# A change to a kernel

A Trainium2 kernel in raw Bass. Each change is traced through the code before it is run; then its result is given, and at the end why.

## The inputs

From the reference program:

~~~python
kernel_name = 'mk_conv_preact_d4_conv_nchw16_r4_534e66'
~~~

The reference program's inputs, by name, type and shape:

~~~text
x: float32 [8, 16, 32, 32]
L0_conv_W: float32 [4, 4, 48, 48, 3, 3]
L0_conv_b: float32 [4, 4, 48]
L1_conv_K: float32 [3, 3, 16, 16]
L3_conv_W: float32 [4, 4, 48, 48, 3, 3]
L3_conv_b: float32 [4, 4, 48]
~~~

## The kernel

This version passes the check below.

~~~python
from contextlib import ExitStack
import numpy as np
import concourse.bass as bass
from concourse import mybir
F32 = mybir.dt.float32
F16 = mybir.dt.float16
ALU = mybir.AluOpType
ACT = mybir.ActivationFunctionType
AX = mybir.AxisListType
COLS, ROWS = 4, 4
N_GRID = COLS * ROWS
C = 16
RIGHT, UP, DOWN = range(3)
IMAGES, SIDE = 8, 32
HALVES = 2
NI = IMAGES // HALVES
PAIRS = SIDE // 2
PITCH = SIDE + 2
STORED = PAIRS + 1
PIX = PAIRS * SIDE
Q = 2 * C
TAPS = 6
W_SCALE = 256.0
GN_EPS = 1e-05
BANKS = 8
T_RING = 4
W_RING = 6
RAW_RING = 3
COPIED_BY = {
    (0, 0): ("dve", "dve", "act"),
    (0, 1): ("dve", "act", "sp"),
    (0, 2): ("dve", "act", "sp"),
    (3, 0): ("dve", ("act", "act", "dve", "dve")),
    (3, 1): ("dve", ("act", "act", "dve", "dve")),
    (3, 2): ("dve", ("act", "act", "dve", "dve")),
}
ENTRY_SHARE = 3
NOT_PACKED = ((1, 0), (1, 1), (3, 1), (3, 2))
COPIED_COLS = (0, COLS - 1)
ORDER = sorted(((c, r) for c in range(COLS) for r in range(ROWS)), key=lambda cr: (2 * cr[0] + cr[1], cr[0]))
def streams_in(c, r):
    if c == 0:
        return [DOWN]
    return [RIGHT] + [UP] * (r < ROWS - 1) + [DOWN] * (r > 0)
def streams_out(c, r):
    if c == COLS - 1:
        return [RIGHT] if r == ROWS - 1 else [DOWN]
    return [RIGHT] + [UP] * (r > 0) + [DOWN] * (r < ROWS - 1)
def copied(c, r):
    return [DOWN] if c in COPIED_COLS and DOWN in streams_out(c, r) else []
def copied_by(c, r, n, t):
    who = COPIED_BY[c, r][n]
    return who if isinstance(who, str) else who[t]
def target(c, r, stream):
    return {RIGHT: (c + 1, r), UP: (c + 1, r - 1), DOWN: (c, r + 1)}[stream]
ONE, TWO, TWO_PACKED, THREE, THREE_PACKED = range(5)
def scheme(c, r):
    plain = (c, r) in NOT_PACKED
    return {1: ONE, 2: TWO if plain else TWO_PACKED, 3: THREE if plain else THREE_PACKED}[len(streams_in(c, r))]
def places(c, r, stream):
    ins = streams_in(c, r)
    i = ins.index(stream)
    if len(ins) == 1:
        return [(0, 0, 0), (1, 1, 0), (0, 2, 0)]
    if len(ins) == 2:
        return [(0, i, 0), (1, 2 + i, 0)]
    return [(0, i, 0), (1, i, 1)]
def products(how):
    def taps(rows, plane, first):
        return [(rows, plane, tap % 2, tap // 2, first + tap) for tap in range(TAPS)]
    if how == ONE:
        return taps(3 * Q, 0, 0)
    if how == TWO:
        return taps(4 * Q, 0, 0) + taps(2 * Q, 0, TAPS)
    if how == TWO_PACKED:
        return taps(4 * Q, 0, 0) + [(4 * Q, 1, 0, dx, TAPS + dx) for dx in range(3)]
    if how == THREE:
        return taps(3 * Q, 0, 0) + taps(3 * Q, 1, 0) + taps(3 * Q, 0, TAPS)
    return taps(4 * Q, 0, 0) + [(3 * Q, 2, off, 0, 2 * TAPS + off) for off in range(2)] + taps(4 * Q, 1, TAPS)
WEIGHTS = {
    ONE: (3 * Q, TAPS, [(slice(2 * Q, 3 * Q), slice(0, TAPS), slice(0, TAPS))]),
    TWO: (4 * Q, TAPS, [(slice(0, 2 * Q), slice(0, TAPS), slice(TAPS, 2 * TAPS))]),
    TWO_PACKED: (4 * Q, TAPS, [(slice(2 * Q * off, 2 * Q * off + 2 * Q), slice(off, TAPS, 2), slice(TAPS, TAPS + 3))
                               for off in range(2)]),
    THREE: (3 * Q, TAPS, [(slice(0, 3 * Q), slice(0, TAPS), slice(TAPS, 2 * TAPS))]),
    THREE_PACKED: (4 * Q, 2 * TAPS + 2, [(slice(3 * Q, 4 * Q), slice(0, 2 * TAPS), slice(0, 2 * TAPS)),
                                         (slice(0, 3 * Q), slice(2 * TAPS, 2 * TAPS + 2), slice(2 * TAPS, 2 * TAPS + 2))]),
}
BLOCKS = 2 * TAPS + 2
TILES = {1: 4, 2: 2, 3: 1}
PACK_BANK = 0
PACK_FAR = 4
PACK_EARLY = 2
CONV = (-1, -1)
SETS = [("L0", c, r) for c, r in ORDER] + [("L1",) + CONV] + [("L3", c, r) for c, r in ORDER]
def set_shape(s):
    if s[0] == "L1":
        return 1, 1
    return len(streams_in(*s[1:])), len(streams_out(*s[1:]))
def scheme_of(s):
    return ONE if s[0] == "L1" else scheme(*s[1:])
def banks_of(n_out):
    return NI // TILES[n_out]
BUSY_N = 256
GROUPS = {(0, 0): 1, (0, 1): 1, (0, 2): 2}
NORM_BUSY = (10, 0, 10)
CONV_BUSY = (0, 0)
GATES_BUSY = 0
ENTRY_BUSY = (28, 0)
CELL_BUSY = {(3, 2, 0): 14, (3, 2, 1): 2, (3, 3, 0): 2, (3, 3, 1): 10}
BOTH = None
def program_order():
    first, second = ([("cell", i, b) for i in range(n, n + N_GRID) for b in range(HALVES)] for n in (0, N_GRID + 1))
    return ([("norm", 0, BOTH)] + first + [("norm", 1, BOTH)] + [("conv", N_GRID, b) for b in range(HALVES)] +
            [("norm", 2, BOTH), ("gates", 2, BOTH), ("norm", 3, BOTH)] + second)
def jobs_of(st):
    return {"norm": 2, "gates": 1, "conv": 1}.get(st[0]) or banks_of(set_shape(SETS[st[1]])[1])
def build(nc, x, weights, biases, consts, out):
    with ExitStack() as ctx:
        def sb(name, shape, dt):
            return ctx.enter_context(nc.sbuf_tensor(name, shape, dt))
        def sem(name):
            return ctx.enter_context(nc.semaphore(name))
        res = sb("res", [128, HALVES, PIX], F32)
        inp = [[sb(f"inp{b}{r}", [128, NI, 2, STORED, PITCH], F16) for r in range(ROWS)] for b in range(HALVES)]
        cell_out = [[sb(f"cell_out{b}{k}", [128, NI, 2, STORED, PITCH], F16) for k in range(2)] for b in range(HALVES)]
        normed16 = [sb(f"normed16_{b}", [128, 2, STORED, PITCH], F16) for b in range(HALVES)]
        normed = sb("normed", [128, HALVES, PIX], F32)
        zeros = sb("zeros", [128, BUSY_N], F16)
        act_out = sb("act_out", [128, T_RING, PIX], F32)
        raw = sb("raw", [128, RAW_RING, BLOCKS * 3 * Q], F32)
        w16 = sb("w16", [128, W_RING, BLOCKS * 3 * Q], F16)
        shifts = {(b, r): sb(f"shifts{b}{r}", [3 * Q, NI, STORED, SIDE], F16) for b in range(HALVES) for r in range(1, ROWS - 1)}
        bias = sb("bias", [128, 2 * COLS * ROWS], F32)
        const = sb("const", [128, 257], F32)
        averager, partner, row_mask = const[:, 0:128], const[:, 128:256], const[:, 256:257]
        stat6 = sb("stat6", [128, HALVES, 6], F32)
        own = sb("own", [128, HALVES, 2], F32)
        mean, offset, share, var4, root, inverse, better, scale = (
            sb(name, [128, HALVES], F32) for name in
            ("mean", "offset", "share", "var4", "root", "inverse", "better", "scale"))
        rowsum = sb("rowsum", [128, HALVES, SIDE], F32)
        prod = sb("prod", [128, HALVES, PIX], F32)
        gate = sb("gate", [128, HALVES, PAIRS], F32)
        bank = [ctx.enter_context(nc.psum_tensor(f"bank{i}", [128, PIX], F32)) for i in range(BANKS)]
        x_loaded = [sem(f"x_loaded{b}") for b in range(HALVES)]
        consts_loaded = sem("consts_loaded")
        raw_loaded = [sem(f"raw_loaded{i}") for i in range(RAW_RING)]
        raw_scaled = sem("raw_scaled")
        raw_high = sem("raw_high")
        low_step = sem("low_step")
        weights_ready = sem("weights_ready")
        zeroed = sem("zeroed")
        zeros_ready = sem("zeros_ready")
        sums_ready = sem("sums_ready")
        act_bank_read = sem("act_bank_read")
        dve_bank_read = sem("dve_bank_read")
        high_done = sem("high_done")
        cell_written = sem("cell_written")
        dve_step = sem("dve_step")
        stat_ready = sem("stat_ready")
        var_ready = sem("var_ready")
        root_ready = sem("root_ready")
        rowsum_ready = sem("rowsum_ready")
        high_split = sem("high_split")
        low_split = sem("low_split")
        dve_shifted = sem("dve_shifted")
        act_shifted = sem("act_shifted")
        dve_entered = sem("dve_entered")
        act_entered = sem("act_entered")
        stored = sem("stored")
        dve_shift_done = sem("dve_shift_done")
        act_shift_done = sem("act_shift_done")
        packed_early = sem("packed_early")
        packed = sem("packed")
        dve_moved = sem("dve_moved")
        act_moved = sem("act_moved")
        moved = {(b, r, s): sem(f"moved{b}_{r}_{s}") for b in range(HALVES) for r in range(ROWS) for s in range(3)}
        program = program_order()
        order = [(st, k) for st in program for k in range(jobs_of(st))]
        jobs = {st: [j for j, (o, _) in enumerate(order) if o == st] for st in program}
        emptied, counts = {}, {act_bank_read: 0, dve_bank_read: 0}
        for st in program:
            signal = act_bank_read if st[0] == "cell" else dve_bank_read
            for j in jobs[st]:
                counts[signal] += 1
                emptied[j] = (signal, counts[signal])
        norms = [st for st in program if st[0] == "norm"]
        feeds = {0: 0, 1: N_GRID, 3: N_GRID + 1}
        entries = [(i, b) for i in feeds.values() for b in range(HALVES)]
        halves = {b: [st for st in program if st[0] == "cell" and st[2] == b] for b in range(HALVES)}
        def moves(st):
            _, i, b = st
            _, c, r = SETS[i]
            outs = streams_out(c, r)
            tiles = TILES[len(outs)]
            source = cell_out[b][cell_no[st] % 2]
            each = NI // tiles
            found = []
            for s in sorted(outs, reverse=True):
                g = outs.index(s)
                tc, tr = target(c, r, s)
                if tc == COLS:
                    continue
                together = len(streams_in(tc, tr)) == 3
                for n, (part, quad, plane) in enumerate(places(tc, tr, s)[:1 if together else None]):
                    parts, planes = (slice(0, 2),) * 2 if together else (slice(part, part + 1), slice(plane, plane + 1))
                    for t in range(tiles):
                        if s in copied(c, r) and copied_by(c, r, n, t) != "sp":
                            continue
                        for par in range(2):
                            p = 128 // tiles * t + Q * g + C * par
                            d = Q * quad + C * par
                            found.append((moved[b, tr, s], source[p:p + C, 0:each, parts, 0:PAIRS],
                                          inp[b][tr][d:d + C, t * each:t * each + each, planes, par:par + PAIRS]))
            return found
        def copies(st, engine, k):
            _, i, b = st
            _, c, r = SETS[i]
            outs = streams_out(c, r)
            tiles = TILES[len(outs)]
            each = NI // tiles
            source = cell_out[b][cell_no[st] % 2]
            found = []
            for s in copied(c, r):
                tc, tr = target(c, r, s)
                for n, (part, quad, plane) in enumerate(places(tc, tr, s)):
                    for t in range(tiles):
                        if copied_by(c, r, n, t) != engine:
                            continue
                        p = 128 // tiles * t + Q * outs.index(s)
                        first = k + 1 - min(group_of(st), each)
                        to = inp[b][tr][:, t * each + first:t * each + k + 1, plane]
                        found.append(((to[Q * quad:Q * quad + Q, :, 1:STORED], source[p:p + Q, first:k + 1, part, 0:PAIRS]),
                                      (to[Q * quad:Q * quad + C], source[p:p + C, first:k + 1, part])))
            return found
        def group_of(st):
            return GROUPS.get(SETS[st[1]][1:], NI)
        copiers = {"dve": (dve_shift_done, dve_moved), "act": (act_shift_done, act_moved)}
        cells = [st for st in program if st[0] == "cell"]
        cell_no = {st: n for b in range(HALVES) for n, st in enumerate(halves[b])}
        packing = [st for st in cells if scheme(*SETS[st[1]][1:]) in (TWO_PACKED, THREE_PACKED)]
        packed_at = {}
        for st in packing:
            n, (_, c, r) = program.index(st), SETS[st[1]]
            def newest(streams):
                sources = [{RIGHT: (c - 1, r), UP: (c - 1, r + 1), DOWN: (c, r - 1)}[s] for s in streams]
                return max(m for m, o in enumerate(program[:n])
                           if o[0] == "cell" and o[2] == st[2] and SETS[o[1]][1:] in sources)
            ins = streams_in(c, r)
            if len(ins) == 3:
                at = program[max(n - PACK_EARLY, newest(ins[:2]) + 2)]
                packed_at.setdefault((at, 0), []).append(("early", st))
                ins = ins[2:]
            near = newest(ins) > n - PACK_FAR
            at = program[n - (1 if near else 2)]
            soon = DOWN in ins and DOWN in copied(c, r - 1)
            packed_at.setdefault((at, 0 if soon else min(PACK_BANK, len(jobs[at]) - 1) + 1), []).append(("late", st))
        places_of = sorted(packed_at, key=lambda a: (program.index(a[0]), a[1]))
        late = [st for place in places_of for which, st in packed_at[place] if which == "late"]
        early = [st for place in places_of for which, st in packed_at[place] if which == "early"]
        pack_no = {st: n + 1 for n, st in enumerate(late)}
        early_no = {st: n + 1 for n, st in enumerate(early)}
        copying = [st for st in cells if copied(*SETS[st[1]][1:])]
        copied_before = {st: sum(len(jobs[o]) for o in copying[:n]) for n, st in enumerate(copying)}
        totals = {}
        arrivals, left, copied_from = {}, {}, {}
        for st in cells:
            _, i, b = st
            _, c, r = SETS[i]
            if (c, r) != (0, 0):
                for s in streams_in(c, r):
                    arrivals[st, s] = []
                    if r and s in copied(c, r - 1) and s == DOWN:
                        if (b, r, s) in totals:
                            arrivals[st, s].append((moved[b, r, s], totals[b, r, s]))
                        above = next(o for o in halves[b] if SETS[o[1]] == (SETS[i][0], c, r - 1))
                        copied_from[st, s] = above
                        arrivals[st, s] += [(done, copied_before[above] + len(jobs[above])) for _, done in copiers.values()]
                    else:
                        arrivals[st, s].append((moved[b, r, s], totals[b, r, s]))
            for s in streams_out(c, r):
                tc, tr = target(c, r, s)
                n = len([m for m in moves(st) if m[0] is moved[b, tr, s]]) if tc < COLS else 0
                if n:
                    totals[b, tr, s] = totals.get((b, tr, s), 0) + 16 * n
                    left.setdefault(st, []).append((moved[b, tr, s], totals[b, tr, s]))
            if st in copied_before:
                left.setdefault(st, []).extend((done, copied_before[st] + len(jobs[st])) for _, done in copiers.values())
        def written(st):
            return emptied[jobs[st][-1]][1]
        block = ctx.enter_context(nc.Block())
        @block.sync
        def _(sp):
            def load_weights(i):
                rows, blocks, _ = WEIGHTS[scheme_of(SETS[i])]
                width = blocks * set_shape(SETS[i])[1] * Q
                if i >= RAW_RING:
                    sp.wait_ge(weights_ready, i - RAW_RING + 1)
                sp.dma_start(raw[0:rows, i % RAW_RING, 0:width], weights[i, 0:rows, 0:width]).then_inc(
                    raw_loaded[i % RAW_RING], 16)
            for b in range(HALVES):
                sp.dma_start(res[:, b, :], x[b]).then_inc(x_loaded[b], 16)
            sp.dma_start(const[:, :], consts).then_inc(consts_loaded, 16)
            sp.dma_start(bias[:, :], biases).then_inc(consts_loaded, 16)
            for i in range(RAW_RING):
                load_weights(i)
            ahead = RAW_RING
            for st in cells:
                sp.wait_ge(cell_written, written(st))
                for signal, source, to in moves(st):
                    sp.dma_start(to, source).then_inc(signal, 16)
                while st[2] == 0 and ahead < len(SETS) and ahead <= st[1] + RAW_RING:
                    load_weights(ahead)
                    ahead += 1
            for b in range(HALVES):
                sp.dma_start(out[b], res[:, b, :]).then_inc(stored, 16)
            sp.wait_ge(stored, 16 * HALVES)
        @block.gpsimd
        def _(pool):
            pool.memset(zeros[:, :], 0.0).then_inc(zeros_ready, 1)
            for b in range(HALVES):
                last = pool.memset(normed16[b][:, :, :, :], 0.0)
            last.then_inc(zeroed, 1)
            for b in range(HALVES):
                for r in range(ROWS):
                    pool.memset(inp[b][r][:, :, 0, 0:STORED:PAIRS, :], 0.0)
                    last = pool.memset(inp[b][r][:, :, 1, 0:STORED:PAIRS, :], 0.0)
            last.then_inc(zeroed, 1)
            n_lows = 0
            for i, s in enumerate(SETS):
                rows, blocks, lows = WEIGHTS[scheme_of(s)]
                m = set_shape(s)[1] * Q
                width = blocks * m
                slot = i % W_RING
                f = raw[0:rows, i % RAW_RING, 0:width]
                pool.wait_ge(raw_loaded[i % RAW_RING], 16 * (i // RAW_RING + 1))
                if i >= W_RING:
                    kind = "conv" if SETS[i - W_RING][0] == "L1" else "cell"
                    pool.wait_ge(sums_ready, jobs[kind, i - W_RING, HALVES - 1][-1] + 1)
                if i == 1:
                    pool.wait_ge(zeroed, 3)
                if i:
                    pool.wait_ge(weights_ready, i)
                pool.tensor_scalar(f, f, W_SCALE, None, ALU.mult).then_inc(raw_scaled, 1)
                pool.wait_ge(raw_scaled, i + 1)
                pool.tensor_copy(w16[0:rows, slot, 0:width], f).then_inc(raw_high, 1)
                pool.wait_ge(raw_high, i + 1)
                f, w = (v.rearrange("p (k m) -> p k m", m=m) for v in (raw[:, i % RAW_RING, 0:blocks * m],
                                                                       w16[:, slot, 0:BLOCKS * m]))
                for n, (lanes, loaded, to) in enumerate(lows):
                    if n:
                        n_lows += 1
                        low.then_inc(low_step, 1)
                        pool.wait_ge(low_step, n_lows)
                    low = pool.tensor_tensor(w[lanes, to], f[lanes, loaded], w[lanes, loaded], ALU.subtract)
                low.then_inc(weights_ready, 1)
                if i == 0:
                    pool.wait_ge(weights_ready, 1)
                    for b in range(HALVES):
                        for k in range(2):
                            for part in range(2):
                                pool.memset(cell_out[b][k][:, :, part, :, 0:PITCH:PITCH - 1], 0.0)
                                last = pool.memset(cell_out[b][k][:, :, part, PAIRS, 1:1 + SIDE], 0.0)
                    last.then_inc(zeroed, 1)
        @block.tensor
        def _(pe):
            def conv(st, k):
                _, i, b = st
                n_in, n_out = set_shape(SETS[i])
                m, tiles = n_out * Q, TILES[n_out]
                r = 0 if st[0] == "conv" else SETS[i][2]
                steps = products(scheme_of(SETS[i]))
                j = jobs[st][k]
                for n, (rows, plane, off, dx, block_no) in enumerate(steps):
                    if k == 0 and st in pack_no and plane == 1 and steps[n - 1][1] != 1:
                        pe.wait_ge(packed, pack_no[st])
                    for t in range(tiles):
                        p, image = 128 // tiles * t, t * len(jobs[st]) + k
                        source = shifts[b, r][0:rows, image] if plane == 2 else inp[b][r][0:rows, image, plane]
                        last = pe.matmul(bank[j % BANKS][p:p + m, :],
                                         w16[0:rows, i % W_RING, block_no * m:block_no * m + m],
                                         source[:, off:off + PAIRS, dx:dx + SIDE],
                                         start=n == 0, stop=n == len(steps) - 1)
                last.then_inc(sums_ready, 1)
            def still_missing(st, s, k):
                if (st, s) not in copied_from:
                    return 0
                n = len(jobs[copied_from[st, s]])
                group = min(group_of(copied_from[st, s]), n)
                needed = max(image % n for image in range(k, NI, len(jobs[st])))
                return n - group * (needed // group + 1)
            def keep_busy(j, n):
                for _ in range(n):
                    pe.matmul(bank[j % BANKS][:, 0:BUSY_N], zeros[:, 0:128], zeros[:, :], start=True, stop=True)
            pe.wait_ge(zeros_ready, 1)
            for j, (st, k) in enumerate(order):
                kind, i, b = st
                if j >= BANKS:
                    pe.wait_ge(*emptied[j - BANKS])
                if kind == "norm":
                    keep_busy(j, NORM_BUSY[0 if i == 0 else 1 if k == 0 else 2])
                elif kind == "gates":
                    keep_busy(j, GATES_BUSY)
                elif kind == "conv":
                    keep_busy(j, CONV_BUSY[b])
                elif k == 0 and (i, b) in entries:
                    keep_busy(j, ENTRY_BUSY[b])
                elif k == 0:
                    keep_busy(j, CELL_BUSY.get((SETS[i][1], SETS[i][2], b), 0))
                if j == 0:
                    pe.wait_ge(consts_loaded, 32)
                if kind == "norm":
                    pe.wait_ge(stat_ready, 2 * i + k + 1)
                    pe.matmul(bank[j % BANKS][:, 0:HALVES], averager, share[:, :] if k else own[:, :, 0],
                              start=True, stop=True).then_inc(sums_ready, 1)
                elif kind == "gates":
                    pe.wait_ge(rowsum_ready, 1)
                    pe.matmul(bank[j % BANKS][:, 0:HALVES * SIDE], partner, rowsum[:, :, :].rearrange("p b x -> p (b x)"),
                              start=True, stop=True).then_inc(sums_ready, 1)
                else:
                    if k == 0:
                        pe.wait_ge(zeroed, 2)
                        pe.wait_ge(weights_ready, i + 1)
                    if (i, b) not in entries:
                        for s in streams_in(*SETS[i][1:]):
                            for signal, count in arrivals[st, s] if k == 0 or (st, s) in copied_from else []:
                                if signal is not moved[b, SETS[i][2], s]:
                                    count -= still_missing(st, s, k)
                                pe.wait_ge(signal, count)
                        if k == 0:
                            if st in early_no:
                                pe.wait_ge(packed_early, early_no[st])
                    if (i, b) in entries:
                        n = NI * entries.index((i, b)) + TILES[set_shape(SETS[i])[1]] * (k + 1)
                        pe.wait_ge(dve_entered, n)
                        pe.wait_ge(act_entered, n)
                    conv(st, k)
        def enter(eng, copy, i, b, shifted, entered):
            n = entries.index((i, b))
            tiles = TILES[set_shape(SETS[i])[1]]
            images = [t * (NI // tiles) + k for k in range(NI // tiles) for t in range(tiles)]
            def shares(j):
                on_act = images.index(j) < ENTRY_SHARE
                if shifted is act_shifted:
                    return [(0, 2)] * on_act
                return [(0, 0), (1, 1)] + [(0, 2)] * (not on_act)
            for k in range(0, NI, tiles):
                for j in images[k:k + tiles]:
                    for part, quad in shares(j):
                        last = copy(inp[b][0][Q * quad:Q * quad + Q, j, 0, 1:STORED, :],
                                    normed16[b][Q * j:Q * j + Q, part, 0:PAIRS, :])
                last.then_inc(shifted, tiles)
                eng.wait_ge(shifted, NI * n + k + tiles)
                for j in images[k:k + tiles]:
                    for part, quad in shares(j):
                        last = copy(inp[b][0][Q * quad:Q * quad + C, j, 0, :, :],
                                    normed16[b][Q * j:Q * j + C, part, :, :])
                last.then_inc(entered, tiles)
        def copier(eng, copy, name):
            shift_done, done = copiers[name]
            def shift(st, k):
                if st in copied_before and (k + 1) % min(group_of(st), len(jobs[st])) == 0:
                    eng.wait_ge(cell_written, emptied[jobs[st][k]][1])
                    for (to, source), _ in copies(st, name, k):
                        last = copy(to, source)
                    last.then_inc(shift_done, min(group_of(st), len(jobs[st])))
            def even_rows(st, k):
                if st in copied_before and (k + 1) % min(group_of(st), len(jobs[st])) == 0:
                    eng.wait_ge(shift_done, copied_before[st] + k + 1)
                    for _, (to, source) in copies(st, name, k):
                        last = copy(to, source)
                    last.then_inc(done, min(group_of(st), len(jobs[st])))
            return shift, even_rows
        @block.scalar
        def _(act):
            shift, even_rows = copier(act, act.copy, "act")
            act.wait_ge(consts_loaded, 32)
            act.wait_ge(zeroed, 2)
            n = 0
            for st in program:
                kind, i, b = st
                if kind == "norm":
                    act.wait_ge(var_ready, i + 1)
                    act.activation(root[:, :], var4[:, :], ACT.Sqrt).then_inc(root_ready, 1)
                    if i in feeds:
                        for b in range(HALVES):
                            act.wait_ge(high_split, entries.index((feeds[i], b)) + 1)
                            enter(act, act.copy, feeds[i], b, act_shifted, act_entered)
                elif kind == "cell":
                    _, c, r = SETS[i]
                    p = 3 * Q if set_shape(SETS[i])[1] == 3 else 128
                    col = (0 if i < N_GRID else N_GRID) + c * ROWS + r
                    for k, j in enumerate(jobs[st]):
                        act.wait_ge(sums_ready, j + 1)
                        if n >= T_RING:
                            act.wait_ge(cell_written, n - T_RING + 1)
                        act.activation(act_out[0:p, n % T_RING, :], bank[j % BANKS][0:p, :], ACT.Relu,
                                       bias=bias[0:p, col:col + 1], scale=1.0 / W_SCALE).then_inc(act_bank_read, 1)
                        n += 1
                        if k > 1:
                            even_rows(st, k - 2)
                        if k:
                            shift(st, k - 1)
                    if k:
                        even_rows(st, k - 1)
                    shift(st, k)
                    even_rows(st, k)
        @block.vector
        def _(dve):
            done = [0]
            def step(ins):
                done[0] += 1
                ins.then_inc(dve_step, 1)
                dve.wait_ge(dve_step, done[0])
            def norm(st):
                n = st[1]
                mean_job, var_job = jobs[st]
                for b in range(HALVES):
                    if n == 0:
                        dve.wait_ge(x_loaded[b], 16)
                    last = dve.bn_stats(stat6[:, b, :], res[:, b, :])
                step(last)
                for b in range(HALVES):
                    last = dve.bn_aggr(own[:, b, :], stat6[:, b, :])
                last.then_inc(stat_ready, 1)
                dve.wait_ge(sums_ready, mean_job + 1)
                dve.tensor_copy(mean[:, :], bank[mean_job % BANKS][:, 0:HALVES])
                dve.tensor_tensor(offset[:, :], own[:, :, 0], bank[mean_job % BANKS][:, 0:HALVES],
                                  ALU.subtract).then_inc(dve_bank_read, 1)
                dve.wait_ge(dve_bank_read, emptied[mean_job][1])
                for b in range(HALVES):
                    last = dve.scalar_tensor_tensor(share[:, b:b + 1], offset[:, b:b + 1], offset[:, b:b + 1],
                                                    own[:, b, 1:2], ALU.mult, ALU.add)
                last.then_inc(stat_ready, 1)
                dve.wait_ge(sums_ready, var_job + 1)
                dve.tensor_scalar(var4[:, :], bank[var_job % BANKS][:, 0:HALVES], GN_EPS, 0.25,
                                  ALU.add, ALU.mult).then_inc(dve_bank_read, 1)
                dve.wait_ge(dve_bank_read, emptied[var_job][1])
                dve.sem_inc(var_ready, 1)
                dve.wait_ge(root_ready, n + 1)
                step(dve.reciprocal(inverse[:, :], root[:, :]))
                for b in range(HALVES):
                    last = dve.scalar_tensor_tensor(better[:, b:b + 1], var4[:, b:b + 1], inverse[:, b:b + 1],
                                                    root[:, b:b + 1], ALU.mult, ALU.add)
                step(last)
                step(dve.reciprocal(scale[:, :], better[:, :]))
                for b in range(HALVES):
                    ins = dve.tensor_scalar(normed[:, b, :], res[:, b, :], mean[:, b:b + 1], scale[:, b:b + 1],
                                            ALU.subtract, ALU.mult)
                    if n in feeds:
                        step(ins)
                        split(n, b)
                if n not in feeds:
                    step(ins)
            def split(n, b):
                e = entries.index((feeds[n], b)) + 1
                t = normed[:, b, :].rearrange("p (a x) -> p a x", a=PAIRS)
                high = normed16[b][:, 0, 0:PAIRS, 1:1 + SIDE]
                dve.wait_ge(zeroed, 2)
                dve.tensor_copy(high, t).then_inc(high_split, 1)
                dve.wait_ge(high_split, e)
                dve.tensor_tensor(normed16[b][:, 1, 0:PAIRS, 1:1 + SIDE], t, high, ALU.subtract).then_inc(low_split, 1)
                dve.wait_ge(low_split, e)
                enter(dve, dve.tensor_copy, feeds[n], b, dve_shifted, dve_entered)
            def conv_add(st):
                b, j = st[2], jobs[st][0]
                y = bank[j % BANKS][:, :].rearrange("p (a x) -> p a x", a=PAIRS)
                r = res[:, b, :].rearrange("p (a x) -> p a x", a=PAIRS)
                dve.wait_ge(sums_ready, j + 1)
                step(dve.scalar_tensor_tensor(r[:, 0:PAIRS - 1, 0:SIDE - 1], y[:, 0:PAIRS - 1, 0:SIDE - 1],
                                              1.0 / W_SCALE, r[:, 0:PAIRS - 1, 0:SIDE - 1], ALU.mult, ALU.add))
                dve.scalar_tensor_tensor(r[:, PAIRS - 1, 0:SIDE - 1], y[:, PAIRS - 1, 0:SIDE - 1], row_mask,
                                         r[:, PAIRS - 1, 0:SIDE - 1], ALU.mult, ALU.add).then_inc(dve_bank_read, 1)
                dve.wait_ge(dve_bank_read, emptied[j][1])
            def gates(st):
                j = jobs[st][0]
                t, pr = ([v[:, b, :].rearrange("p (a x) -> p a x", a=PAIRS) for b in range(HALVES)]
                         for v in (normed, prod))
                for b in range(HALVES):
                    last = dve.tensor_reduce(rowsum[:, b, :], t[b].rearrange("p a x -> p x a"), AX.X, ALU.add)
                last.then_inc(rowsum_ready, 1)
                dve.wait_ge(sums_ready, j + 1)
                for b in range(HALVES):
                    total = bank[j % BANKS][:, b * SIDE:b * SIDE + SIDE].unsqueeze(1).broadcast_to([128, PAIRS, SIDE])
                    last = dve.tensor_tensor(pr[b], t[b], total, ALU.mult)
                last.then_inc(dve_bank_read, 1)
                dve.wait_ge(dve_bank_read, emptied[j][1])
                for b in range(HALVES):
                    last = dve.tensor_reduce(gate[:, b, :], pr[b], AX.X, ALU.add)
                step(last)
                for b in range(HALVES):
                    dots = gate[:, b, :].unsqueeze(2).broadcast_to([128, PAIRS, SIDE])
                    last = dve.scalar_tensor_tensor(pr[b], dots, 0.0, t[b], ALU.is_gt, ALU.mult)
                step(last)
                for b in range(HALVES):
                    last = dve.tensor_tensor(res[:, b, :], res[:, b, :], prod[:, b, :], ALU.add)
                step(last)
            def pack(at, bank_no):
                for which, st in packed_at.get((at, bank_no), []):
                    _, i, b = st
                    r = SETS[i][2]
                    to = inp[b][r]
                    ins = streams_in(*SETS[i][1:])
                    waits = ins[:2] if which == "early" else ins[-1:] if len(ins) == 3 else ins
                    for s in waits:
                        for signal, count in arrivals[st, s]:
                            dve.wait_ge(signal, count)
                    if which == "early":
                        for dx in range(3):
                            dve.tensor_copy(shifts[b, r][Q * dx:Q * dx + Q], to[0:Q, :, 0, :, dx:dx + SIDE])
                        dve.tensor_copy(to[3 * Q:4 * Q, :, 0], to[Q:2 * Q, :, 0]).then_inc(packed_early, 1)
                    elif len(ins) == 3:
                        dve.tensor_copy(to[3 * Q:4 * Q, :, 1], to[2 * Q:3 * Q, :, 0]).then_inc(packed, 1)
                    else:
                        for off in range(2):
                            last = dve.tensor_copy(to[2 * Q * off:2 * Q * off + 2 * Q, :, 1, 0:PAIRS],
                                                   to[0:2 * Q, :, 0, off:off + PAIRS])
                        last.then_inc(packed, 1)
            def cell(st):
                _, i, b = st
                last_cell = SETS[i][1:] == (COLS - 1, ROWS - 1)
                p = 3 * Q if set_shape(SETS[i])[1] == 3 else 128
                n = cell_no[st]
                if n >= 2:
                    for signal, count in left.get(halves[b][n - 2], []):
                        dve.wait_ge(signal, count)
                if n < 2:
                    dve.wait_ge(zeroed, 3)
                for k, j in enumerate(jobs[st]):
                    pack(st, k)
                    m = emptied[j][1] - 1
                    t = act_out[0:p, m % T_RING, :]
                    dve.wait_ge(act_bank_read, m + 1)
                    if last_cell:
                        dve.tensor_tensor(res[:, b, :], res[:, b, :], t, ALU.add).then_inc(cell_written, 1)
                        dve.wait_ge(cell_written, m + 1)
                    else:
                        t = t.rearrange("p (a x) -> p a x", a=PAIRS)
                        high = cell_out[b][n % 2][0:p, k, 0, 0:PAIRS, 1:1 + SIDE]
                        low = cell_out[b][n % 2][0:p, k, 1, 0:PAIRS, 1:1 + SIDE]
                        dve.tensor_copy(high, t).then_inc(high_done, 1)
                        highs[0] += 1
                        if k:
                            shift(st, k - 1)
                        dve.wait_ge(high_done, highs[0])
                        dve.tensor_tensor(low, t, high, ALU.subtract).then_inc(cell_written, 1)
                    if k:
                        even_rows(st, k - 1)
                shift(st, k)
                pack(st, len(jobs[st]))
                even_rows(st, k)
            highs = [0]
            shift, even_rows = copier(dve, dve.tensor_copy, "dve")
            for st in program:
                if st[0] == "norm":
                    norm(st)
                elif st[0] == "gates":
                    gates(st)
                elif st[0] == "conv":
                    conv_add(st)
                else:
                    cell(st)
    return nc
def to_lanes(x):
    v = x.reshape(HALVES, NI, C, PAIRS, 2, SIDE).transpose(0, 1, 4, 2, 3, 5)
    return np.ascontiguousarray(v.reshape(HALVES, 128, PIX))
def from_lanes(v):
    v = v.reshape(HALVES, NI, 2, C, PAIRS, SIDE).transpose(0, 1, 3, 4, 2, 5)
    return np.ascontiguousarray(v.reshape(IMAGES, C, SIDE, SIDE))
def weight_set(w, outs, how):
    n_in = w.shape[1] // C
    v = np.zeros((n_in, 2, C, 3, 2, len(outs), 2, C), w.dtype)
    for g, o in enumerate(outs):
        part = w[o * C:o * C + C].reshape(C, n_in, C, 3, 3)
        for off in range(2):
            for p_in in range(2):
                for p_out in range(2):
                    ky = 2 * off - p_in - p_out + 1
                    if 0 <= ky < 3:
                        v[:, p_in, :, :, off, g, p_out, :] = part[:, :, :, ky, :].transpose(1, 2, 3, 0)
    m = len(outs) * Q
    v = v.reshape(n_in * Q, TAPS * m)
    if how == THREE_PACKED:
        a = np.concatenate([v, v[Q:2 * Q]])
        b = np.concatenate([v, v[2 * Q:3 * Q]])
        shifts = v[0:Q].reshape(Q, 3, 2 * m).transpose(1, 0, 2).reshape(3 * Q, 2 * m)
        c = np.concatenate([shifts, np.zeros((Q, 2 * m), w.dtype)])
        return np.concatenate([a, b, c], axis=1)
    return np.concatenate([v] * {ONE: 3, TWO: 2, TWO_PACKED: 2, THREE: 1}[how])
def kernel(x, L0_conv_W, L0_conv_b, L1_conv_K, L3_conv_W, L3_conv_b):
    import concourse.bacc as bacc
    from concourse.bass_utils import run_bass_kernel_spmd
    x, k1 = np.asarray(x), np.asarray(L1_conv_K)
    grids = {"L0": (np.asarray(L0_conv_W), np.asarray(L0_conv_b)), "L3": (np.asarray(L3_conv_W), np.asarray(L3_conv_b))}
    weights = np.zeros((len(SETS), 128, BLOCKS * 3 * Q), np.float32)
    biases = np.zeros((128, 2 * N_GRID), np.float32)
    for i, (layer, c, r) in enumerate(SETS):
        n_in, n_out = set_shape(SETS[i])
        if layer == "L1":
            w = k1.reshape(C, 3, 3, C).transpose(3, 0, 1, 2)
            outs = [0]
        else:
            outs = streams_out(c, r)
            w = grids[layer][0][c, r][:, :n_in * C]
            lanes = np.stack([grids[layer][1][c, r].reshape(3, C)[o] for o in outs])
            lanes = np.repeat(lanes[:, None], 2, axis=1).reshape(-1)
            lanes = np.tile(lanes, TILES[n_out])
            biases[:len(lanes), (0 if layer == "L0" else N_GRID) + c * ROWS + r] = lanes
        v = weight_set(w, outs, scheme_of(SETS[i]))
        weights[i, :v.shape[0], :v.shape[1]] = v
    lane = np.arange(128)
    image, parity, channel = lane // Q, lane // C % 2, lane % C
    same_image = image[:, None] == image[None, :]
    same_group = same_image & (channel[:, None] // 2 == channel[None, :] // 2)
    partners = same_image & (channel[:, None] % 8 == channel[None, :] % 8) & (channel[:, None] != channel[None, :])
    consts = np.zeros((128, 257), np.float32)
    consts[:, 0:128] = np.where(same_group, 0.25, 0.0)
    consts[:, 128:256] = np.where(partners, 1.0, 0.0)
    consts[:, 256] = np.where(parity == 0, 1.0 / W_SCALE, 0.0)
    arrays = {"x_in": to_lanes(x), "weights_in": weights, "biases_in": biases, "consts_in": consts}
    nc = bacc.Bacc("TRN2", target_bir_lowering=False, num_devices=1)
    args = [nc.dram_tensor(n, a.shape, F32, kind="ExternalInput").ap() for n, a in arrays.items()]
    out = nc.dram_tensor("x_out", (HALVES, 128, PIX), F32, kind="ExternalOutput").ap()
    build(nc, *args, out)
    result = run_bass_kernel_spmd(nc, [arrays], core_ids=[0])
    return from_lanes(result.results[0]["x_out"])
~~~

## The check

Each version is built for the chip and then run in the instruction-level simulator with its race detector on. The run must end, and the outputs must be finite and agree with the reference within bounds. A version can fail by a data race, a semaphore race, a deadlock, NaN or inf, wrong values, a read of memory that it has not written, or a refusal by the build. The simulator fills memory that was never written with NaN and refuses most reads of bytes that still belong to an earlier tile. The race detector takes semaphore waits and drains, with what follows from them, as order. Queue order serves between TensorE's matmuls and transposes, except in the row-tile case below; on another engine it does not order a compute instruction's write after an earlier compute instruction's read, whatever the distance. It also counts as data races, when nothing orders them, two engines on one PSUM bank and 32-partition quadrant, reads included; two matmuls from different row tiles of one tiling mode into one bank and quadrant; and two Pool instructions in which different Q7 cores both read or both write the same 16 partitions, the cores being counted from each operand's start partition. A wait on an engine's compute instruction covers its earlier compute instructions. Most reads of SBUF or PSUM bytes last written under another tensor's name are refused, padding included.

## Change 1, to the kernel above

~~~diff
--- before.py
+++ after.py
@@ -34,6 +34,8 @@
     (3, 1): ("dve", ("act", "act", "dve", "dve")),
     (3, 2): ("dve", ("act", "act", "dve", "dve")),
 }
+ACT_SHIFTS = {}
+ACT_SHIFTS_AHEAD = 4
 ENTRY_SHARE = 3
 NOT_PACKED = ((1, 0), (1, 1), (3, 1), (3, 2))
 COPIED_COLS = (0, COLS - 1)
@@ -111,10 +113,11 @@
 BOTH = None
 def program_order():
     first, second = ([("cell", i, b) for i in range(n, n + N_GRID) for b in range(HALVES)] for n in (0, N_GRID + 1))
-    return ([("norm", 0, BOTH)] + first + [("norm", 1, BOTH)] + [("conv", N_GRID, b) for b in range(HALVES)] +
-            [("norm", 2, BOTH), ("gates", 2, BOTH), ("norm", 3, BOTH)] + second)
+    return ([("stats", 0, 0), ("stats", 0, 1), ("norm", 0, BOTH)] + first[:-1] + [("stats", 1, 0), first[-1]] +
+            [("stats", 1, 1), ("norm", 1, BOTH), ("conv", N_GRID, 0), ("stats", 2, 0), ("conv", N_GRID, 1)] +
+            [("stats", 2, 1), ("norm", 2, BOTH), ("gates", 2, BOTH), ("norm", 3, BOTH)] + second)
 def jobs_of(st):
-    return {"norm": 2, "gates": 1, "conv": 1}.get(st[0]) or banks_of(set_shape(SETS[st[1]])[1])
+    return {"norm": 2, "gates": 1, "conv": 1, "stats": 0}[st[0]] if st[0] != "cell" else banks_of(set_shape(SETS[st[1]])[1])
 def build(nc, x, weights, biases, consts, out):
     with ExitStack() as ctx:
         def sb(name, shape, dt):
@@ -162,6 +165,7 @@
         var_ready = sem("var_ready")
         root_ready = sem("root_ready")
         rowsum_ready = sem("rowsum_ready")
+        gated = sem("gated")
         high_split = sem("high_split")
         low_split = sem("low_split")
         dve_shifted = sem("dve_shifted")
@@ -172,6 +176,7 @@
         dve_shift_done = sem("dve_shift_done")
         act_shift_done = sem("act_shift_done")
         packed_early = sem("packed_early")
+        act_shifts = sem("act_shifts")
         packed = sem("packed")
         dve_moved = sem("dve_moved")
         act_moved = sem("act_moved")
@@ -259,6 +264,7 @@
         places_of = sorted(packed_at, key=lambda a: (program.index(a[0]), a[1]))
         late = [st for place in places_of for which, st in packed_at[place] if which == "late"]
         early = [st for place in places_of for which, st in packed_at[place] if which == "early"]
+        shifted_on_act = [st for st in program if st in early and SETS[st[1]][1:] in ACT_SHIFTS]
         pack_no = {st: n + 1 for n, st in enumerate(late)}
         early_no = {st: n + 1 for n, st in enumerate(early)}
         copying = [st for st in cells if copied(*SETS[st[1]][1:])]
@@ -431,6 +437,8 @@
                         if k == 0:
                             if st in early_no:
                                 pe.wait_ge(packed_early, early_no[st])
+                            if st in shifted_on_act:
+                                pe.wait_ge(act_shifts, shifted_on_act.index(st) + 1)
                     if (i, b) in entries:
                         n = NI * entries.index((i, b)) + TILES[set_shape(SETS[i])[1]] * (k + 1)
                         pe.wait_ge(dve_entered, n)
@@ -474,6 +482,16 @@
             return shift, even_rows
         @block.scalar
         def _(act):
+            def make_shifts(at):
+                for st in shifted_on_act:
+                    if program.index(st) - ACT_SHIFTS_AHEAD == program.index(at):
+                        _, i, b = st
+                        r = SETS[i][2]
+                        for signal, count in arrivals[st, RIGHT]:
+                            act.wait_ge(signal, count)
+                        for dx in range(ACT_SHIFTS[SETS[i][1:]]):
+                            last = act.copy(shifts[b, r][Q * dx:Q * dx + Q], inp[b][r][0:Q, :, 0, :, dx:dx + SIDE])
+                        last.then_inc(act_shifts, 1)
             shift, even_rows = copier(act, act.copy, "act")
             act.wait_ge(consts_loaded, 32)
             act.wait_ge(zeroed, 2)
@@ -488,6 +506,7 @@
                             act.wait_ge(high_split, entries.index((feeds[i], b)) + 1)
                             enter(act, act.copy, feeds[i], b, act_shifted, act_entered)
                 elif kind == "cell":
+                    make_shifts(st)
                     _, c, r = SETS[i]
                     p = 3 * Q if set_shape(SETS[i])[1] == 3 else 128
                     col = (0 if i < N_GRID else N_GRID) + c * ROWS + r
@@ -513,14 +532,16 @@
                 done[0] += 1
                 ins.then_inc(dve_step, 1)
                 dve.wait_ge(dve_step, done[0])
+            last_stats = [None]
+            def stats(st):
+                _, n, b = st
+                if n == 0:
+                    dve.wait_ge(x_loaded[b], 16)
+                last_stats[0] = dve.bn_stats(stat6[:, b, :], res[:, b, :])
             def norm(st):
                 n = st[1]
                 mean_job, var_job = jobs[st]
-                for b in range(HALVES):
-                    if n == 0:
-                        dve.wait_ge(x_loaded[b], 16)
-                    last = dve.bn_stats(stat6[:, b, :], res[:, b, :])
-                step(last)
+                step(last_stats[0])
                 for b in range(HALVES):
                     last = dve.bn_aggr(own[:, b, :], stat6[:, b, :])
                 last.then_inc(stat_ready, 1)
@@ -594,8 +615,10 @@
                     last = dve.scalar_tensor_tensor(pr[b], dots, 0.0, t[b], ALU.is_gt, ALU.mult)
                 step(last)
                 for b in range(HALVES):
-                    last = dve.tensor_tensor(res[:, b, :], res[:, b, :], prod[:, b, :], ALU.add)
-                step(last)
+                    dve.tensor_tensor(res[:, b, :], res[:, b, :], prod[:, b, :], ALU.add).then_inc(gated, 1)
+                for b in range(HALVES):
+                    dve.wait_ge(gated, b + 1)
+                    stats(("stats", 3, b))
             def pack(at, bank_no):
                 for which, st in packed_at.get((at, bank_no), []):
                     _, i, b = st
@@ -607,7 +630,7 @@
                         for signal, count in arrivals[st, s]:
                             dve.wait_ge(signal, count)
                     if which == "early":
-                        for dx in range(3):
+                        for dx in range(ACT_SHIFTS.get(SETS[i][1:], 0), 3):
                             dve.tensor_copy(shifts[b, r][Q * dx:Q * dx + Q], to[0:Q, :, 0, :, dx:dx + SIDE])
                         dve.tensor_copy(to[3 * Q:4 * Q, :, 0], to[Q:2 * Q, :, 0]).then_inc(packed_early, 1)
                     elif len(ins) == 3:
@@ -653,7 +676,9 @@
             highs = [0]
             shift, even_rows = copier(dve, dve.tensor_copy, "dve")
             for st in program:
-                if st[0] == "norm":
+                if st[0] == "stats":
+                    stats(st)
+                elif st[0] == "norm":
                     norm(st)
                 elif st[0] == "gates":
                     gates(st)
~~~

### Trace

1. Hunks in order.
 - `ACT_SHIFTS = {}` and `ACT_SHIFTS_AHEAD = 4`: new constants.
 - `program_order`: adds `("stats", n, b)` entries. One of them stands between `first[-2]` and `first[-1]`.
 - `jobs_of`: stats gives 0; a cell gives its bank count.
 - Semaphores: `gated` and `act_shifts` are new.
 - `shifted_on_act`: new list, used by a new PE wait and by `make_shifts` on ScalarE.
 - `stats()`: `bn_stats` into `stat6` moves out of `norm`; `norm` does `step(last_stats[0])`.
 - `gates`: the `res` adds increment `gated`, followed by stats 3.
 - `pack`: the shifts loop starts at `ACT_SHIFTS.get(..., 0)`.
 - VectorE dispatch: a branch for stats.

2. Is anything live behind `ACT_SHIFTS`? The dict is empty, so `shifted_on_act` is an empty list. `make_shifts` emits nothing, the PE wait on `act_shifts` is never emitted, and the loop `range(0, 3)` equals the old `range(3)`. That hunk is inert.

3. Does the host-side table building survive the new entries? `order` takes `range(0)` jobs for stats, so job numbers are unchanged. `jobs[st]` is an empty list, and `emptied` walks it harmlessly. `cells`, `halves` and `norms` filter on the kind. In `newest`, `o[0] == "cell"` is tested before `SETS[o[1]]`. The PE loop runs over `order`, so it never sees stats. ScalarE's loop has branches only for norm and cell. No Python error appears here.

4. Is `bn_stats` ordered after the writes of `res`?
 - Stats 0: `dve.wait_ge(x_loaded[b], 16)` precedes each half.
 - Stats (1, 0): `cell` for (3,3) half 0 ends each job with `dve.wait_ge(cell_written, m + 1)`, which covers the `res` add. Half 1 has the same before stats (1, 1).
 - Stats (2, b): `conv_add` ends with `dve.wait_ge(dve_bank_read, emptied[j][1])`, and its first add is inside `step`.
 - Stats 3: `dve.wait_ge(gated, b + 1)` before each half, and `gated` goes 1, 2.

5. Does `step(last_stats[0])` attach to the right instruction? In each of the four uses the second half's `bn_stats` is the last VectorE compute instruction before `norm`: stats (0,1), (1,1), (2,1), and stats 3 at the end of `gates`. No other `step` lies between, so `done[0]` matches. The wait covers the engine's earlier half-0 `bn_stats` too. Overwriting `stat6` after an earlier `bn_aggr` read: that `bn_aggr` is followed by `stat_ready`, the PE matmul and `dve.wait_ge(sums_ready, mean_job + 1)`, so the read is ordered first.

6. Does anything use positions in `program`? The packing plan does: `n = program.index(st)`, `at = program[max(n - PACK_EARLY, newest(ins[:2]) + 2)]` and `at = program[n - (1 if near else 2)]`. The place `at` is served only by `pack(st, k)` and `pack(st, len(jobs[st]))` inside `cell`. The question is whether some `at` is now a stats entry.

7. Leading entries shift every cell of the first grid alike, so relative places are kept for `first[:-1]`. In the second grid the cells are contiguous after `norm 3`. Its first packed cell, (1,2), stands about a dozen entries in, because (0,0) to (0,3) use `ONE` and (1,0), (1,1) are in `NOT_PACKED`. Its places are all cells.

8. The one cell with a stats entry inside its window is `first[-1]`, cell (3,3) half 1. `ORDER` sorts by 2c+r: (2,3) and (3,1) at 7, (3,2) at 8, (3,3) at 9. Around the end of the first grid, with n the index of (3,3) half 1:
 - n-4: (3,2) half 0
 - n-3: (3,2) half 1
 - n-2: (3,3) half 0
 - n-1: `("stats", 1, 0)`

9. Is (3,3) packed? `streams_in(3, 3)` is `[RIGHT, DOWN]`, and (3,3) is not in `NOT_PACKED`, so the scheme is `TWO_PACKED` and it enters `packing`. Its sources are (2,3) and (3,2). `newest` gives n-3. `near = newest(ins) > n - PACK_FAR` is n-3 > n-4, true. So `at = program[n - 1]`, which is `("stats", 1, 0)`. `soon` is true, as `copied(3, 2)` is `[DOWN]`, so the key is `(("stats", 1, 0), 0)`. Before the change, n-1 was (3,3) half 0, whose `pack(st, 0)` emitted it.

10. Does anything serve that key now? The dispatch is `if st[0] == "stats": stats(st)`, and `stats` has only a wait and `bn_stats`. No `pack(("stats", 1, 0), 0)` call exists. The two copies into plane 1 of `inp[1][3]` and their `.then_inc(packed, 1)` are never emitted.

11. What does PE wait for? `late` still lists the cell, so `pack_no` includes it. Packed schemes per half are (1,2), (1,3), (2,0) to (2,3), (3,0) and (3,3): 8 cells, 16 over both halves. The stats place is the last one of the first grid, so `pack_no` is 16. `conv` at k = 0 reaches the first plane-1 product of `TWO_PACKED` and issues `pe.wait_ge(packed, 16)`. Emitted increments before it total 15.

12. Could a later `packed` increment release it? The next ones belong to the second grid, on VectorE, after `cell` of (3,3) half 1. That cell waits on `act_bank_read`, ScalarE waits on `sums_ready` for that job, and the increment sits on PE's last matmul of the job, after the blocked wait. Inside the same cell, `pack(st, 0)` finds no entry (step 7). So PE waits on VectorE, VectorE on ScalarE, and ScalarE on PE.

13. Could PE be stopped earlier by another fault? The 15 earlier packs keep their places and waits, and (3,3) half 0 is packed at (3,2) half 1, a cell. Operands of the moved `bn_stats` are unchanged. Nothing in the first grid before this cell has altered ordering.

14. Weighing: the moved statistics, `gated` and the inert shifts close. The lost pack for (3,3) half 1 of the first grid is certain on every schedule: `packed` stops at 15 against a wait for 16. The unfilled plane is never read, because PE stops before it. The forecast is a hang in the first grid's last cell.

Verdict before the run: it deadlocks (chance of passing: 2 in 100).

### Result

The version deadlocked.

~~~text
DeadlockException: Deadlock detected!
simulate(): machine quiescent with 38 timeline(s) still parked — deadlock:
  core 0 I-2750: parked on SemWait { wait: SyncWait { sync_type: semaphore, id: 134, ant_name: Some("packed"), wait_mode: sem_ge_imm, wait_value: Some(16), wait_reg: None }, receive_overhead_ns: 29 }
  core 0 I-351: parked on SemWait { wait: SyncWait { sync_type: semaphore, id: 116, ant_name: Some("cell_written"), wait_mode: sem_ge_imm, wait_value: Some(80), wait_reg: None }, receive_overhead_ns: 0 }
  core 0 I-5015: parked on SemWait { wait: SyncWait { sync_type: semaphore, id: 112, ant_name: Some("sums_ready"), wait_mode: sem_ge_imm, wait_value: Some(82), wait_reg: None }, receive_overhead_ns: 4 }
  core 0 I-6143: parked on SemWait { wait: SyncWait { sync_type: semaphore, id: 113, ant_name: Some("act_bank_read"), wait_mode: sem_ge_imm, wait_value: Some(80), wait_reg: None }, receive_overhead_ns: 7 }
~~~

## Trying a fix

Steps 9 to 11 found it: `packed` parks PE at 16, with `cell_written` 80, `sums_ready` 82 and `act_bank_read` 80 behind it. Places must be counted over `cells`, which restores the passing plan. `make_shifts` counts over `program` alike, inert while `ACT_SHIFTS` is empty, and is mended too.

~~~diff
--- before.py
+++ after.py
@@ -248,16 +248,16 @@
         packed_at = {}
         for st in packing:
-            n, (_, c, r) = program.index(st), SETS[st[1]]
+            n, (_, c, r) = cells.index(st), SETS[st[1]]
             def newest(streams):
                 sources = [{RIGHT: (c - 1, r), UP: (c - 1, r + 1), DOWN: (c, r - 1)}[s] for s in streams]
-                return max(m for m, o in enumerate(program[:n])
-                           if o[0] == "cell" and o[2] == st[2] and SETS[o[1]][1:] in sources)
+                return max(m for m, o in enumerate(cells[:n])
+                           if o[2] == st[2] and SETS[o[1]][1:] in sources)
             ins = streams_in(c, r)
             if len(ins) == 3:
-                at = program[max(n - PACK_EARLY, newest(ins[:2]) + 2)]
+                at = cells[max(n - PACK_EARLY, newest(ins[:2]) + 2)]
                 packed_at.setdefault((at, 0), []).append(("early", st))
                 ins = ins[2:]
             near = newest(ins) > n - PACK_FAR
-            at = program[n - (1 if near else 2)]
+            at = cells[n - (1 if near else 2)]
             soon = DOWN in ins and DOWN in copied(c, r - 1)
             packed_at.setdefault((at, 0 if soon else min(PACK_BANK, len(jobs[at]) - 1) + 1), []).append(("late", st))
@@ -485,5 +485,5 @@
             def make_shifts(at):
                 for st in shifted_on_act:
-                    if program.index(st) - ACT_SHIFTS_AHEAD == program.index(at):
+                    if cells.index(st) - ACT_SHIFTS_AHEAD == cells.index(at):
                         _, i, b = st
                         r = SETS[i][2]
~~~

Every place is now a cell, so `pack` serves all 16 packs of the first grid, the last at the start of (3,3) half 0, as before the change. The grids become adjacent in `cells`, but the first packed cell of the second grid stands far enough in that no place crosses. The remaining risk is a race hidden by the hang in the moved statistics or `gated`; steps 4 and 5 order those, and both `gated` increments come from one engine in order. Chance of passing: 94 in 100.

The patched version passed the check.

The pass confirms that counting over `cells` ends the hang and that the moved statistics and `gated` hold in the check; the patched version was not run on a chip. The patch cures the fault, adds no wait and gives up no part of the change. The edit in `make_shifts` emits nothing while `ACT_SHIFTS` is empty, so it is not proven. No other place to mend shows in the plan.

## Why change 1 failed

Every place in the packing plan must be an entry for which `pack` is called, and only `cell` calls it. The rule comes from the code. Before the change, the same offsets were safe because no other entry stood between first-grid cells. A chip (not run) would hang too: the Trainium skill's page on debugging hangs lists unsatisfiable semaphore waits as a cause.

The trace in hindsight. The forecast was right, and steps 9 to 11 decided it. Recounting gives the same figures: 8 packed cells per half, 16 over both, and (3,3) half 1 last among them. The failing run settles that nothing stops the kernel before this cell. Norms 1 to 3, the convolutions and `gates` lie behind the hang, so of the two versions that carry the change only the patched one reached them; its pass bears out steps 4 and 5 on the moved statistics and `gated`.

To carry over. When entries of a new kind are inserted into a schedule list, check each offset such as `program[n - 1]` into it: the entry it now lands on must be of a kind whose code performs the work planned there, or the matching semaphore count falls short.
